# A change to a kernel

A Trainium2 kernel in raw Bass. Each change is traced through the code before it is run; then its result is given, and at the end why.

## The inputs

The reference program's inputs, by name, type and shape:

~~~text
x: float32 [100000, 128]
src: int32 [50000]
dst: int32 [50000]
edge_attr_16: float32 [50000, 16]
edge_weight: float32 [50000]
L0_gnn_Ws: float32 [3, 128, 128]
L0_gnn_bs: float32 [3, 128]
L0_gnn_gammas: float32 [3, 128]
L0_gnn_betas: float32 [3, 128]
L1_gnn_wpool1: float32 [128, 128]
L1_gnn_bpool1: float32 [128]
L1_gnn_wself1: float32 [128, 128]
L1_gnn_weve1: float32 [128, 128]
L1_gnn_wconv1: float32 [2]
L1_gnn_bconv1: float32 [1]
L1_gnn_bias1: float32 [128]
L1_gnn_wpool2: float32 [128, 128]
L1_gnn_bpool2: float32 [128]
L1_gnn_wself2: float32 [128, 128]
L1_gnn_weve2: float32 [128, 128]
L1_gnn_wconv2: float32 [2]
L1_gnn_bconv2: float32 [1]
L1_gnn_bias2: float32 [128]
L2_gnn_W1_l: float32 [128, 128]
L2_gnn_W1_r: float32 [128, 128]
L2_gnn_b1: float32 [128]
L2_gnn_W2_l: float32 [128, 128]
L2_gnn_W2_r: float32 [128, 128]
L2_gnn_b2: float32 [128]
L3_gnn_Wl: float32 [128, 128]
L3_gnn_bl: float32 [128]
L3_gnn_Wr: float32 [128, 128]
L3_gnn_br: float32 [128]
L3_gnn_We: float32 [16, 128]
L3_gnn_att: float32 [4, 32]
L3_gnn_bias: float32 [128]
L3_gnn_gamma: float32 [128]
L3_gnn_beta: float32 [128]
~~~

## The kernel

This version passes the check below. Parts that the changes do not touch are left out, as marked.

~~~python
from contextlib import ExitStack
import concourse.bass as bass
from concourse import mybir
F32 = mybir.dt.float32
I32 = mybir.dt.int32
U8 = mybir.dt.uint8
ALU = mybir.AluOpType
ACT = mybir.ActivationFunctionType
AX = mybir.AxisListType
P = 128
D = 128
T = 8
H = 4
CH = P * T
HALF = CH // 2
BN_EPS = 1e-5
# ... lines 17 to 22 stand in the diff
    def __init__(self, n_nodes, n_edges):
        self.n, self.e = n_nodes, n_edges
        self.node_chunks = -(-n_nodes // CH)
        self.edge_chunks = -(-n_edges // CH)
        self.edge_tiles = self.edge_chunks * T
        self.edges_padded = self.edge_chunks * CH
        self.node_pairs, self.edge_pairs = self.node_chunks // 2, self.edge_chunks // 2
        assert self.node_chunks % 2 == 0 and self.edge_chunks % 2 == 1 and self.edge_pairs > 2
        self.last_nodes = n_nodes - (self.node_chunks - 1) * CH
        assert self.last_nodes % T == 0 and n_nodes < FAR
        self.last_rows = self.last_nodes // T
    def rows(self, c):
        return self.last_rows if isinstance(c, int) and c == self.node_chunks - 1 else P
def used_before(c, lag):
    return not isinstance(c, int) or c >= lag
# ... lines 38 to 45 left out
def node_rows(t, c, sh):
    if isinstance(c, int) and c == sh.node_chunks - 1:
        part = t[0:sh.last_nodes, :]
    elif isinstance(c, int):
        part = t[sh.n - CH * (c + 1):sh.n - CH * c, :]
    else:
        part = t[bass.ds((sh.n - CH) - c * CH, CH), :]
    return part.rearrange("(p j) f -> p j f", j=T)
# ... lines 54 to 63 left out
    def sb(self, name, shape, dt=F32):
        return self.stack.enter_context(self.nc.sbuf_tensor(f"{self.name}_{name}", shape, dt))
# ... lines 66 to 73 left out
def spread_slots(ap, shape):
    return ap.unsqueeze(1).to_broadcast(shape)
def spread_features(ap, shape):
    return ap.unsqueeze(2).to_broadcast(shape)
# ... lines 78 to 92 left out
def load_constants(nc, a, k):
# ... lines 94 to 106 left out
    rows = {"gcn_b0": a["L0_gnn_bs"][0], "gcn_b1": a["L0_gnn_bs"][1], "gcn_b2": a["L0_gnn_bs"][2],
            "eve_b1": a["L1_gnn_bias1"], "eve_b2": a["L1_gnn_bias2"], "eve_r1": a["L1_gnn_bias1"], "eve_r2": a["L1_gnn_bias2"],
            "sage_b1": a["L2_gnn_b1"], "sage_b2": a["L2_gnn_b2"],
            "gat_b": a["L3_gnn_bias"], "blb_row": a["L3_gnn_bl"], "gat_gamma": a["L3_gnn_gamma"], "gat_beta": a["L3_gnn_beta"]}
    heads, width = a["L3_gnn_att"].shape
    with Phase(nc, "const") as ph:
# ... lines 113 to 134 left out
        with nc.Block() as block:
# ... lines 136 to 156 left out
            def _(pe):
                pe.wait_ge(loaded, 16 * len(loads))
                pe.wait_ge(ident_made, 1)
                for i, n in enumerate(turned):
# ... lines 161 to 169 left out
            def _(dve):
                for i, n in enumerate(turned):
# ... lines 172 to 208 left out
def index_tables(nc, a, k, dram, sh):
# ... lines 210 to 212 left out
    with Phase(nc, "index") as ph:
# ... lines 214 to 222 left out
        zero = ph.sb("zero", [P, sh.node_chunks * T])
# ... lines 224 to 227 left out
        filled = ph.sem("filled")
# ... lines 229 to 242 left out
        with nc.Block() as block:
            @block.gpsimd
            def _(pool):
                pool.memset(ints["src"][:, :, :], 0).then_inc(filled, 1)
                pool.memset(ints["dst"][:, :, :], FAR).then_inc(filled, 1)
                pool.memset(ints["prev"][:, :, :], -1).then_inc(filled, 1)
                pool.memset(flts["ew"][:, :, :], 0.0).then_inc(filled, 1)
                pool.memset(k["first_dst"][:, :], -1).then_inc(filled, 1)
                pool.memset(zero[:, :], 0.0).then_inc(filled, 1)
                pool.memset(no_run[:, :], 0).then_inc(filled, 1)
                pool.memset(k["edge_idx"][:, sh.edge_chunks, :, :], 0).then_inc(filled, 1)
                pool.memset(k["ready"][:, :], sh.n - 1).then_inc(filled, 1)
                pool.memset(k["dst_idx"][:, sh.edge_tiles:], 0).then_inc(filled, 1)
# ... lines 256 to 258 left out
            def _(sp):
                sp.wait_ge(filled, 10)
# ... lines 261 to 268 left out
                sp.dma_start(dram["degree"].rearrange("(p c) o -> p (c o)", p=P), zero[:, :]).then_inc(zeroed, 16)
                whole = (groups - 1) * P * P
                for i, (rows, out) in enumerate(((dst_rows, dp[1:1 + sh.edges_padded]), (ew_rows, dram["edge_ew"]),
# ... lines 272 to 278 left out
                sp.dma_start(k["ready"][0:1, 2:2 + firsts].unsqueeze(2), each, allow_slow_non_contiguous=True).then_inc(firsts_in, 16)
# ... lines 280 to 282 left out
            def _(dve):
# ... lines 284 to 294 left out
                for i, n in enumerate(order):
# ... lines 296 to 319 left out
            def _(pe):
                def turn_rows(i):
# ... lines 322 to 325 left out
                    for g, r in enumerate(rows_of):
# ... lines 327 to 329 left out
                for i, n in enumerate(order):
                    if i >= 2:
                        pe.wait_ge(in_sb, i - 1)
                    for g, r in enumerate(rows_of):
# ... lines 334 to 343 left out
def tiles_of(h):
    return range(H * h, H * h + H)
# ... lines 346 to 396 left out
class GatNodes:
    def __init__(self, ph, k, dram, sh, table, out):
        self.ph, self.k, self.sums_dram, self.sh, self.table, self.out = ph, k, dram["sums_gat"], sh, table, out
# ... lines 400 to 412 left out
    def load(self, sp, m, scattered):
        ph, sh = self.ph, self.sh
        for b in range(2):
            c = m * 2 + b
            sp.wait_ge(self.z1_done[b], m + 1)
            sp.sem_inc(ph.gate, 1)
            sp.wait_ge(self.xb_done[b], m + 1)
            sp.sem_inc(ph.gate, 1)
            sp.dma_start(self.x[b][0:sh.rows(c), :, :], node_rows(self.table, c, sh)).then_inc(self.x_in[b], 16)
        for s, n in enumerate(scattered):
            if not isinstance(n, int) or n > 0:
                sp.wait_ge(ph.scattered[s], 16 * T * n)
                sp.sem_inc(ph.gate, 1)
        for b in range(2):
            c = m * 2 + b
            sp.dma_start(self.sums[b][0:sh.rows(c), :, :], node_rows(self.sums_dram, c, sh)).then_inc(self.sums_in[b], 16)
# ... lines 429 to 433 left out
    def norm1(self, act, m, b, between=None):
        n = self.sh.rows(m * 2 + b)
        act.wait_ge(self.ln1[b].ready, m + 1)
        self.ln1[b].apply(act, self.z2[b], self.z1[b], n, 0, H)
        if between:
            between.take_root(act, m, self.k["ln_eps"])
        self.ln1[b].apply(act, self.z2[b], self.z1[b], n, H, T).then_inc(self.normed[b], 1)
    def norm2(self, act, m, b, n, between=None):
        act.wait_ge(self.ln2[b].ready, m + 1)
        act.wait_ge(self.stored[b], 16 * m + 16)
        self.ln2[b].apply(act, self.o[b], self.z2[b], n, 0, H)
        if between:
            between.take_root(act, m, self.k["ln_eps"])
        self.ln2[b].apply(act, self.o[b], self.z2[b], n, H, T).then_inc(self.out_ready[b], 1)
    def store(self, act, m, b):
        c = m * 2 + b
        act.dma_start(node_rows(self.out, c, self.sh), self.o[b][0:self.sh.rows(c), :, :]).then_inc(self.stored[b], 16)
    def store_before(self, act, m):
        act.wait_ge(self.out_ready[1], m + 1)
        act.sem_inc(self.ph.gate, 1)
        if isinstance(m, int):
# ... lines 455 to 460 left out
    def scalar(self, act, m, scattered):
# ... lines 462 to 490 left out
    def add_beta(self, dve, m, b):
        n = self.sh.rows(m * 2 + b)
        dve.tensor_tensor(self.xb[b][0:n, :, :], self.x[b][0:n, :, :], spread_slots(self.k["gat_beta"][0:n, :], [n, T, D]),
                          ALU.add).then_inc(self.xb_done[b], 1)
    def mult_gamma(self, dve, m, b):
        n = self.sh.rows(m * 2 + b)
        dve.wait_ge(self.normed[b], m + 1)
        dve.tensor_tensor(self.z2[b][0:n, :, :], self.z2[b][0:n, :, :], spread_slots(self.k["gat_gamma"][0:n, :], [n, T, D]),
# ... lines 499 to 504 left out
    def vector(self, dve, m, scattered):
# ... lines 506 to 547 left out
class Norm:
    def __init__(self, ph, name, slots, newton=False, copies=1):
# ... lines 550 to 552 left out
        self.root = ph.sb(f"{name}_root", [P, slots])
# ... lines 554 to 586 left out
    def solve_scale(self, dve, turn, copy=0):
        base, t, scale = turn * self.steps, self.tmp, self.scale[copy]
        if not self.newton:
            dve.wait_ge(self.rooted, turn + 1)
            dve.reciprocal(scale[:, :], self.root[:, :]).then_inc(self.step, 1)
# ... lines 592 to 594 left out
    def take_root(self, act, turn, eps):
        act.wait_ge(self.var_ready, turn + 1)
        act.activation(self.root[:, :], self.tmp[:, 1, :], ACT.Sqrt, bias=eps[:, 0:1], scale=1.0 / D).then_inc(self.rooted, 1)
# ... lines 598 to 603 left out
class NodePhase(Phase):
    def __init__(self, nc, name, sh, streams, out):
        super().__init__(nc, name)
        self.sh, self.streams, self.out_dram = sh, streams, out
    def __enter__(self):
# ... lines 609 to 611 left out
        self.gate = self.sem("gate")
        self.out_ready = self.sem("out_ready")
        return self
    def load_program(self, sp, free):
        def step(c, b, q):
            n = self.sh.rows(c)
            for name, src in self.streams.items():
                if used_before(c, 2):
                    for sem, per in free[name]:
                        sp.wait_ge(sem, per * (c - 1))
                        sp.sem_inc(self.gate, 1)
                sp.dma_start(self.buf[name][b][0:n, :, :], node_rows(src, c, self.sh)).then_inc(self.landed[name][b], 16)
        self.node_sweep(sp, step)
    def node_sweep(self, eng, step):
        sweep(eng, self.sh.node_chunks, self.sh.node_chunks - 1, step)
    def have(self, eng, name, b, q):
        eng.wait_ge(self.landed[name][b], 16 * q + 16)
def norm_nodes(nc, k, dram, sh, name, table, x0, out, scale_row, shift_row):
    pairs = sh.node_pairs
    with NodePhase(nc, name, sh, {"y": table, "x0": x0}, out) as ph:
# ... lines 632 to 647 left out
        with nc.Block() as block:
# ... lines 649 to 652 left out
            def _(pool):
                def step(c, b, q):
# ... lines 655 to 657 left out
                    pool.tensor_tensor(x, x, spread_slots(shift_row[0:n, :], [n, T, D]), ALU.add).then_inc(shifted, 1)
                ph.node_sweep(pool, step)
            @block.vector
            def _(dve):
                def unit(m, par):
                    for c, b, i, n in chunks(m, par):
                        ph.have(dve, "y", b, m)
                        if not isinstance(m, int) or m >= 2:
                            dve.wait_ge(ph.out_ready, c - 3)
                        dve.tensor_tensor(z[i][0:n, :, :], ph.buf["y"][b][0:n, :, :], spread_slots(scale_row[0:n, :], [n, T, D]),
# ... lines 668 to 678 left out
            def _(act):
                def unit(m, par):
                    ln.take_root(act, m, k["ln_eps"])
                    act.wait_ge(ln.ready, m + 1)
                    for c, b, i, n in chunks(m, par):
                        if not isinstance(m, int) or m >= 2:
                            act.wait_ge(stored[i], (m - par) * 8)
                        ln.apply(act, o[i], z[i], n, b * T, copy=par).then_inc(ph.out_ready, 1)
                    for c, b, i, n in chunks(m, par):
                        act.wait_ge(ph.out_ready, c + 1)
                        act.dma_start(node_rows(out, c, sh), o[i][0:n, :, :]).then_inc(stored[i], 16)
# ... lines 690 to 692 left out
def merged_sweep(eng, k, sh, edge_unit, node_unit, first_behind=2):
    full, last = sh.edge_pairs, sh.node_pairs - 1
    def ready(j):
        at = slice(j, j + 1) if isinstance(j, int) else bass.ds(j, 1)
        return eng.value_load(k["ready"][0:1, at], min_val=0, max_val=last)
    def nodes(first, end, scattered):
        with eng.If(first < end):
            with eng.Fori(first, end) as m:
                node_unit(m, scattered)
# ... lines 702 to 705 left out
    def unit(par, q):
        j = 2 * q + par
        edge_unit(j, par, q, 4, 4 if not isinstance(j, int) or j else 0)
# ... lines 709 to 729 left out
class Conv(Phase):
    def __init__(self, nc, name, k, dram, sh, table, sums, out, streams, turn_banks, out_banks, fill=None, wide=D):
        super().__init__(nc, name)
        self.fill_table, self.fill_row = fill if fill else (None, None)
        self.wide = wide
        self.k, self.dram, self.sh, self.table, self.out_dram, self.streams = k, dram, sh, table, out, streams
        self.node_sums, self.turn_banks, self.out_banks = sums, turn_banks, out_banks
    def __enter__(self):
        super().__enter__()
        self.rows = [self.sb(f"rows{b}", [P, T, self.wide]) for b in range(4)]
# ... lines 740 to 742 left out
        self.gate = self.sem("gate")
        self.slots = self.sem("slots")
        self.gathered = [self.sem(f"gathered{b}") for b in range(4)]
        self.scattered = [self.sem(f"scattered{b}") for b in range(4)]
# ... lines 747 to 761 left out
        self.filled = self.sem("filled")
# ... lines 763 to 769 left out
    def pool_program(self, pool):
        sh, k = self.sh, self.k
        nodes_end = pool.to_reg(sh.n - 1)
        def copy_indices(c, s):
            pool.tensor_copy(self.idx[s][:, :], k["edge_idx"][:, bass.ds(c, 1), :, :].rearrange("p o a t -> p (o a t)")).then_inc(self.slots, 1)
        def gather(c, s):
            b = s % 4
            if used_before(c, 4):
                pool.wait_ge(self.e_turned, 2 * c - 6)
                pool.sem_inc(self.gate, 1)
                if self.wide > D:
                    pool.wait_ge(self.src_taken, c - 3)
                    pool.sem_inc(self.gate, 1)
            pool.wait_ge(self.slots, c + 1)
            pool.sem_inc(self.gate, 1)
            for t in range(T):
                pool.indirect_dma_start(self.rows[b][:, t, :], None, self.table[:, :],
                                        bass.IndirectOffsetOnAxis(self.idx[s][:, t:t + 1], 0)).then_inc(self.gathered[b], 16)
        def scatter(c, s):
            b = s % 4
            pool.wait_ge(self.e_out_read, 2 * c + 2)
            pool.sem_inc(self.gate, 1)
            for t in range(T):
                pool.indirect_dma_start(self.node_sums[:, :], bass.IndirectOffsetOnAxis(self.idx[s][:, T + t:T + t + 1], 0),
                                        self.result[b][:, t, :], None, bounds_check=nodes_end,
                                        oob_is_err=False).then_inc(self.scattered[b], 16)
        def step(q, s):
            c = 8 * q + s
            if not isinstance(c, int) or c + 2 < sh.edge_chunks:
                if used_before(c, 6):
                    pool.wait_ge(self.scattered[(s + 2) % 4], (2 * q + ((s - 6) // 4 + 1)) * (16 * T))
                    pool.sem_inc(self.gate, 1)
# ... lines 802 to 817 left out
        for b in range(4):
            pool.wait_ge(self.scattered[b], 16 * T * ((sh.edge_chunks + 3 - b) // 4))
    def turn_half(self, pe, j, par, q, i, free):
# ... lines 821 to 825 left out
        for n in range(H):
            mm = pe.transpose(bank[:, n * P:(n + 1) * P], self.rows[b][:, H * (i % 2) + n, 0:D], self.k["ident"][:, :])
        mm.then_inc(self.e_turned, 1)
    def multiply_half(self, pe, j, i, lhs, weight):
# ... lines 830 to 832 left out
        for n in range(H):
            mm = pe.matmul(bank[:, n * D:(n + 1) * D], lhs[:, n * P:(n + 1) * P], weight[:, :], start=True, stop=True)
        mm.then_inc(self.e_multiplied, 1)
    def result_half(self, par, i):
        return self.result[2 * par + i // 2][:, H * (i % 2):H * (i % 2) + H, :]
    def edge_out(self, i):
        return self.e_out[i % self.out_banks][:, :].rearrange("p (t f) -> p t f", f=D)
    def result_free(self, eng, par, q, i):
        if i % 2 == 0 and (not isinstance(q, int) or q >= 1):
            eng.wait_ge(self.scattered[2 * par + i // 2], 16 * T * q)
    def load_nodes(self, sp, m, scattered):
        for name in sorted(self.streams, key=lambda name: name == "sums"):
            for b in range(2):
                c = m * 2 + b
                if name == "y":
                    sp.wait_ge(self.nodes_turned, 2 * m + b + 1)
                    sp.sem_inc(self.gate, 1)
                if name in self.used:
                    sp.wait_ge(self.used[name], 2 * m + b + 1)
                    sp.sem_inc(self.gate, 1)
                if name == "sums" and b == 0:
                    for s, n in enumerate(scattered):
                        if not isinstance(n, int) or n > 0:
                            sp.wait_ge(self.scattered[s], 16 * T * n)
                            sp.sem_inc(self.gate, 1)
                sp.dma_start(self.buf[name][b][0:self.sh.rows(c), :, :],
                             node_rows(self.streams[name], c, self.sh)).then_inc(self.landed[name][b], 16)
        if self.fill_table is not None:
            for b in range(2):
                c = m * 2 + b
                n = self.sh.rows(c)
                sp.dma_start(node_rows(self.fill_table, c, self.sh),
                             spread_slots(self.fill_row[0:n, :], [n, T, D])).then_inc(self.filled, 16)
    def all_filled(self, sp):
        if self.fill_table is not None:
            sp.wait_ge(self.filled, 16 * self.sh.node_chunks)
    def have(self, eng, name, m, b):
        eng.wait_ge(self.landed[name][b], 16 * m + 16)
    def turn_nodes(self, pe, m):
        for i in range(4):
# ... lines 873 to 876 left out
            for t in range(H):
                mm = pe.transpose(self.n_turn[i % 2][:, t * P:t * P + n], self.buf["y"][i // 2][0:n, H * (i % 2) + t, :],
                                  self.k["ident"][0:n, 0:n])
            mm.then_inc(self.n_turned, 1)
    def multiply_nodes(self, pe, m, weight, between=None):
        for i in range(4):
# ... lines 883 to 887 left out
            for t in range(H):
# ... lines 889 to 910 left out
    def store_before(self, act, m, out):
        act.wait_ge(self.finished, 2 * m + 2)
        act.sem_inc(self.gate, 1)
        if isinstance(m, int):
# ... lines 915 to 921 left out
    def store_pair(self, act, m, out):
        for b in range(2):
            c = m * 2 + b
            act.dma_start(node_rows(self.out_dram, c, self.sh), out[b][0:self.sh.rows(c), :, 0:D]).then_inc(self.stored[b], 16)
# ... lines 926 to 932 left out
def scan_start(eng, done, states, g, i):
    if isinstance(g, int) and g == 0:
# ... lines 935 to 937 left out
class GcnEdges:
    def __init__(self, ph, weight, bias, scale_shift):
        self.ph, self.weight, self.bias, self.scale_shift = ph, weight, bias, scale_shift
# ... lines 941 to 956 left out
    def sync(self, sp, j, par, q, halves, back):
        for b in range(halves // 2):
            if not isinstance(j, int) or j >= 1:
                sp.wait_ge(self.weighted, 4 * j + 2 * b - 2)
                sp.sem_inc(self.ph.gate, 1)
            sp.dma_start(self.w_all[b][:, :], self.weights[bass.ds(j * (2 * CH) + b * CH, CH)].partition_broadcast(P)).then_inc(self.w_in[b], 16)
# ... lines 963 to 977 left out
    def take_src_dinv(self, act, j, par, q, halves):
        for b in range(halves // 2):
            act.wait_ge(self.ph.gathered[2 * par + b], 16 * T * q + 16 * T)
            act.activation(self.src_dinv[:, bass.ds(j * (2 * T) + b * T, T)], self.ph.rows[2 * par + b][:, :, D], ACT.Copy).then_inc(self.ph.src_taken, 1)
# ... lines 982 to 999 left out
        ph, ss = self.ph, self.scale_shift
# ... lines 1001 to 1010 left out
        ph, g = self.ph, 4 * j + i
# ... lines 1012 to 1022 left out
    def vector(self, dve, j, par, q, halves, back):
        ph = self.ph
# ... lines 1025 to 1027 left out
        if back:
            wait_from(dve, ph.e_out_read, 4 * j - 4)
            dve.tensor_copy(self.scales[:, 0:back * H], ph.k["dinv_slot"][:, bass.ds((j - 1) * (2 * T), back * H)]).then_inc(self.scales_set, 1)
        for i in range(4):
# ... lines 1032 to 1038 left out
            if i < halves:
                dve.wait_ge(self.weighted, g + 1)
                start = scan_start(dve, self.summed, self.sums, g, i)
                dve.tensor_tensor_scan(self.sums[:, i, :], ph.k["same_run"][:, bass.ds(j * (4 * HALF) + i * HALF, HALF)],
# ... lines 1043 to 1045 left out
def result_of_tiles(dve, ph, par, q, i, scales, bias):
    par, q = before(par, q)
    ph.result_free(dve, par, q, i)
    for t in range(H):
        ins = dve.scalar_tensor_tensor(out=ph.result_half(par, i)[:, t, :], in0=ph.edge_out(i)[:, t, :],
                                       scalar=scales[:, i * H + t:i * H + t + 1], in1=bias[:, :], op0=ALU.mult, op1=ALU.add)
    ins.then_inc(ph.e_out_read, 1)
class EveEdges:
    def __init__(self, ph, no):
        k = ph.k
        self.ph = ph
# ... lines 1057 to 1069 left out
        ph = self.ph
# ... lines 1071 to 1095 left out
    def scalar(self, act, j, par, q, halves, back):
        ph = self.ph
# ... lines 1098 to 1110 left out
        def begin(i):
            g = 4 * j + i
            wait_from(act, self.lo_done, g - 1)
            act.sem_inc(ph.gate, 1)
            act.activation(self.begin[:, i % 2, :], ph.k["same_run"][:, bass.ds(j * (4 * HALF) + i * HALF, HALF)], ACT.Copy,
# ... lines 1116 to 1128 left out
    def vector(self, dve, j, par, q, halves, back):
        ph = self.ph
        def result(jj, p, n, i):
            dve.wait_ge(ph.e_multiplied, 4 * jj + i + 1)
            ph.result_free(dve, p, n, i)
            dve.tensor_tensor(ph.result_half(p, i), ph.edge_out(i), spread_slots(self.bias[:, :], [P, H, D]), ALU.add).then_inc(ph.e_out_read, 1)
# ... lines 1135 to 1139 left out
        def scans(i):
# ... lines 1141 to 1144 left out
            dve.tensor_tensor_scan(self.hi[:, i % 2, :], ph.k["same_run"][:, bass.ds(j * (4 * HALF) + i * HALF, HALF)], self.pT[:, i % 2, :],
# ... lines 1146 to 1167 left out
class SageEdges:
    def __init__(self, ph, weight, bias):
        self.ph, self.weight, self.bias = ph, weight, bias
# ... lines 1171 to 1186 left out
    def vector(self, dve, j, par, q, halves, back):
        ph = self.ph
        if back:
            wait_from(dve, ph.e_out_read, 4 * j - 4)
            dve.tensor_copy(self.scales[:, 0:back * H], ph.k["inv_count"][:, bass.ds((j - 1) * (2 * T), back * H)]).then_inc(self.scales_set, 1)
        for i in range(4):
# ... lines 1193 to 1197 left out
            if i < halves:
                dve.wait_ge(ph.e_turned, g + 1)
                start = scan_start(dve, self.summed, self.sums, g, i)
                dve.tensor_tensor_scan(self.sums[:, i, :], ph.k["same_run"][:, bass.ds(j * (4 * HALF) + i * HALF, HALF)],
                                       ph.e_turn[i % ph.turn_banks][:, :], start, ALU.mult, ALU.add).then_inc(self.summed, 1)
class GcnNodes:
    def __init__(self, ph, no, scale_shift, next_scale_shift, as_rows):
        self.ph, self.no, self.scale_shift, self.next_ss, self.as_rows = ph, no, scale_shift, next_scale_shift, as_rows
# ... lines 1206 to 1226 left out
    def tensor(self, pe, m, scattered):
        ph = self.ph
# ... lines 1229 to 1237 left out
    def tensor_end(self, pe):
        last = self.ph.sh.node_chunks - 2
# ... lines 1240 to 1245 left out
    def scalar(self, act, m, scattered):
        ph = self.ph
# ... lines 1248 to 1250 left out
        ph = self.ph
# ... lines 1252 to 1260 left out
    def vector(self, dve, m, scattered):
        ph, k = self.ph, self.ph.k
        dve.wait_ge(ph.n_out_read, 4 * m + 2)
        for b in range(2):
            n = ph.sh.rows(m * 2 + b)
            column = bass.ds((ph.sh.node_chunks - 1) - m * 2 - b, 1)
# ... lines 1267 to 1271 left out
        for i in range(4):
# ... lines 1273 to 1280 left out
            for t in range(H):
                tt = H * (i % 2) + t
# ... lines 1283 to 1293 left out
    def vector_end(self, dve):
        ph, k, sh = self.ph, self.ph.k, self.ph.sh
        gamma, beta = k[f"gamma{self.no}"], k[f"beta{self.no}"]
        mean, sq, var, m2, root = (self.small[:, i:i + 1] for i in range(5))
        ss, step, gram = self.next_ss, self.bn_step, self.gram
        dve.wait_ge(self.gram_done, sh.node_chunks + 3)
# ... lines 1300 to 1309 left out
        rsqrt(dve, root, var, sq, self.root_step, 0)
        dve.tensor_tensor(ss[:, 0:1], root, gamma[:, :], ALU.mult).then_inc(step, 1)
# ... lines 1312 to 1316 left out
        if self.last:
# ... lines 1318 to 1321 left out
            dve.wait_ge(self.gram_done, sh.node_chunks + 5)
# ... lines 1323 to 1325 left out
class LinearNodes:
    def __init__(self, ph, weight, finish):
        self.ph, self.weight, self.finish = ph, weight, finish
# ... lines 1329 to 1337 left out
    def tensor(self, pe, m, scattered):
# ... lines 1339 to 1349 left out
    def vector(self, dve, m, scattered):
        ph = self.ph
# ... lines 1352 to 1361 left out
        for i in range(4):
            b = i // 2
            n = ph.sh.rows(m * 2 + b)
            half = slice(H * (i % 2), H * (i % 2) + H)
# ... lines 1366 to 1396 left out
    def scalar(self, act, m, scattered):
# ... lines 1398 to 1400 left out
        ph = self.ph
# ... lines 1402 to 1415 left out
    k, sh = ph.k, ph.sh
# ... lines 1417 to 1442 left out
def gcn_conv(nc, k, dram, sh, name, no, table, x0, out, scale_shift, next_scale_shift, as_rows=None, fill=None):
# ... lines 1444 to 1448 left out
    with Conv(nc, name, k, dram, sh, gathered, sums, out, streams, turn_banks=2, out_banks=1, fill=fill, wide=wide) as ph:
        run_conv(nc, ph, GcnEdges(ph, k[f"gcn{no}"], k[f"gcn_b{no}"], scale_shift),
                 GcnNodes(ph, no, scale_shift, next_scale_shift, as_rows))
def eve_conv(nc, k, dram, sh, name, no, table, out, finish, x0=None, fill=None):
    sums = dram["sums_eve%d" % no]
    streams = {"y": table, "sums": sums} | ({"x0": x0} if x0 is not None else {})
    with Conv(nc, name, k, dram, sh, table, sums, out, streams, turn_banks=1, out_banks=1, fill=fill) as ph:
        run_conv(nc, ph, EveEdges(ph, no), LinearNodes(ph, k[f"self{no}"], finish))
def sage_conv(nc, k, dram, sh, name, no, table, out, finish, x0=None, fill=None):
    sums = dram["sums_sage%d" % no]
    streams = {"y": table, "sums": sums} | ({"x0": x0} if x0 is not None else {})
    with Conv(nc, name, k, dram, sh, table, sums, out, streams, turn_banks=2, out_banks=2, fill=fill) as ph:
        run_conv(nc, ph, SageEdges(ph, k[f"sage_l{no}"], k[f"sage_b{no}"]), LinearNodes(ph, k[f"sage_r{no}"], finish))
class Degrees(Phase):
    def __init__(self, nc, k, dram, sh, x, out, fill):
        super().__init__(nc, "deg")
        self.k, self.dram, self.sh, self.x_dram, self.out_dram = k, dram, sh, x, out
        self.fill_table, self.fill_row = fill
    def __enter__(self):
        super().__enter__()
        tiles = self.sh.edge_tiles
        self.pairs = [self.sb(f"pairs{b}", [2, 2 * CH]) for b in range(2)]
        self.sums = [self.sb(f"sums{b}", [2, CH]) for b in range(2)]
        self.both_tab = self.sb("both_tab", [P, tiles, 2])
        self.e_lift, self.e_pos, self.e_root, self.e_inv = (self.sb(n, [P, tiles]) for n in ("e_lift", "e_pos", "e_root", "e_inv"))
        self.deg_slot = [self.sb(f"deg_slot{b}", [P, T]) for b in range(4)]
        self.place_slot = [self.sb(f"place_slot{b}", [P, T], I32) for b in range(8)]
# ... lines 1476 to 1483 stand in the diff
        self.summed, self.turned = self.sem("summed"), self.sem("turned")
        self.deg_ready, self.counts_ready, self.place_set = self.sem("deg_ready"), self.sem("counts_ready"), self.sem("place_set")
        self.scattered = [self.sem(f"scattered{b}") for b in range(4)]
        self.e_lifted, self.e_rooted, self.e_step = self.sem("e_lifted"), self.sem("e_rooted"), self.sem("e_step")
        self.x_in, self.deg_in, self.stored = self.pair("x_in"), self.pair("deg_in"), self.pair("stored")
        self.deg_read, self.lifted, self.rooted = self.sem("deg_read"), self.sem("lifted"), self.sem("rooted")
        self.inverted, self.dinv_ready = self.sem("inverted"), self.sem("dinv_ready")
        self.low_scaled, self.high_scaled = self.pair("low_scaled"), self.pair("high_scaled")
        self.filled = self.sem("filled")
        return self
    def grant(self, pool):
        pool.sem_inc(self.deg_read, 1)
        for b in range(2):
            pool.sem_inc(self.low_scaled[b], 1)
            pool.sem_inc(self.high_scaled[b], 1)
            pool.sem_inc(self.stored[b], 16)
    def pool_program(self, pool):
        sh, k = self.sh, self.k
        nodes_end = pool.to_reg(sh.n - 1)
        def copy_places(c, s):
            pool.tensor_copy(self.place_slot[s][:, :], k["edge_idx"][:, bass.ds(c, 1), 1, :].rearrange("p o t -> p (o t)")).then_inc(self.place_set, 1)
        def step(q, s):
            c, b = 8 * q + s, s % 4
            if not isinstance(c, int) or c + 2 < sh.edge_chunks:
                if used_before(c, 6):
                    pool.wait_ge(self.scattered[(s + 2) % 4], (2 * q + ((s - 6) // 4 + 1)) * (16 * T))
                    pool.sem_inc(self.gate, 1)
                copy_places(c + 2, (s + 2) % 8)
            pool.wait_ge(self.place_set, c + 1)
            pool.sem_inc(self.gate, 1)
            pool.wait_ge(self.deg_ready, c + 1)
            pool.sem_inc(self.gate, 1)
            for t in range(T):
                pool.indirect_dma_start(self.dram["degree"][:, :], bass.IndirectOffsetOnAxis(self.place_slot[s][:, t:t + 1], 0),
                                        self.deg_slot[b][:, t:t + 1], None, bounds_check=nodes_end,
                                        oob_is_err=False).then_inc(self.scattered[b], 16)
# ... lines 1520 to 1529 left out
        for b in range(4):
            pool.wait_ge(self.scattered[b], 16 * T * ((sh.edge_chunks + 3 - b) // 4))
    def sync(self, sp, j, par, q, halves, back):
        n = halves * HALF
        if n == 0:
            return
        if used_before(j, 2):
            sp.wait_ge(self.summed, 2 * j - 2)
            sp.sem_inc(self.gate, 1)
        sp.dma_start(self.k["same_run"][:, bass.ds(j * (2 * CH), n)],
                     self.dram["run_mask"][bass.ds(j * (2 * CH), n)].partition_broadcast(P)).then_inc(self.mask_in[par], 16)
# ... lines 1541 to 1546 stand in the diff
            sp.sem_inc(self.gate, 1)
# ... lines 1548 to 1566 stand in the diff
            pe.wait_ge(self.summed, c + 1)
            pe.sem_inc(self.gate, 1)
            if used_before(c, 2):
                pe.wait_ge(self.counts_ready, c - 1)
                pe.sem_inc(self.gate, 1)
            for t in range(T):
                mm = pe.transpose(self.sums_bank[i][:, t, :], self.sums[i][:, t * P:(t + 1) * P], self.k["ident"][0:2, 0:2])
            mm.then_inc(self.turned, 1)
    def scan(self, dve, j, par, q, i):
# ... lines 1576 to 1584 left out
        dve.tensor_tensor_scan(self.sums[i][:, :], self.k["same_run"][0:2, bass.ds(c * CH, CH)],
                               self.pairs[par][:, i * CH:(i + 1) * CH], start, ALU.mult, ALU.add).then_inc(self.summed, 1)
    def take_sums(self, dve, j, par, q, i):
        c, slot = 2 * j + i, 2 * par + i
        dve.wait_ge(self.turned, c + 1)
        if not isinstance(q, int) or q >= 1:
            dve.wait_ge(self.scattered[slot], 16 * T * q)
        dve.tensor_copy(self.deg_slot[slot][:, :], self.sums_bank[i][:, :, 0]).then_inc(self.deg_ready, 1)
        dve.tensor_copy(self.both_tab[:, bass.ds(c * T, T), :], self.sums_bank[i][:, :, :]).then_inc(self.counts_ready, 1)
    def vector_start(self, dve):
        for b in range(2):
# ... lines 1596 to 1601 stand in the diff
                self.take_sums(dve, j - 1, *before(par, q), i)
            if i < halves // 2:
                self.scan(dve, j, par, q, i)
        if halves == 0:
            self.edge_factors(dve)
    def edge_factors(self, dve):
        k, deg = self.k, self.both_tab[:, :, 0]
        dve.wait_ge(self.counts_ready, self.sh.edge_chunks)
        dve.tensor_scalar(self.e_lift[:, :], deg, 1.0, 1e-12, ALU.add, ALU.max).then_inc(self.e_lifted, 1)
        dve.tensor_scalar(self.e_pos[:, :], deg, 1.0, 0.0, ALU.add, ALU.is_gt).then_inc(self.e_step, 1)
# ... lines 1612 to 1618 left out
            act.wait_ge(self.e_lifted, 1)
            act.activation(self.e_root[:, :], self.e_lift[:, :], ACT.Sqrt).then_inc(self.e_rooted, 1)
    def node_scalar(self, act, m, scattered):
        sh = self.sh
        act.wait_ge(self.lifted, m + 1)
        act.activation(self.root[:, :, :], self.lift[:, :, :], ACT.Sqrt).then_inc(self.rooted, 1)
        act.wait_ge(self.dinv_ready, m + 1)
        for b in range(2):
# ... lines 1627 to 1633 stand in the diff
            c = m * 2 + b
            act.wait_ge(self.low_scaled[b], m + 2)
            act.sem_inc(self.gate, 1)
# ... lines 1637 to 1648 stand in the diff
            dve.wait_ge(self.low_scaled[b], m + 1)
        dve.wait_ge(self.inverted, m + 1)
        dve.wait_ge(self.deg_read, m + 2)
        dve.tensor_tensor(self.dinv[:, :, :], self.inv[:, :, :], self.pos[:, :, :], ALU.mult).then_inc(self.dinv_ready, 1)
        dve.wait_ge(self.dinv_ready, m + 1)
        for b in range(2):
            n = sh.rows(m * 2 + b)
# ... lines 1656 to 1663 stand in the diff
def degrees(nc, k, dram, sh, x, out, fill):
    with Degrees(nc, k, dram, sh, x, out, fill) as ph:
        with nc.Block() as block:
            @block.gpsimd
            def _(pool):
                ph.grant(pool)
# ... lines 1670 to 1691 stand in the diff
    def __init__(self, nc, name, a, k, dram, sh, table):
        super().__init__(nc, name)
        self.k, self.sh, self.table, self.attr_dram = k, sh, table, a["edge_attr_16"]
        self.node_sums = dram["sums_gat"]
        self.heads, self.width = a["L3_gnn_att"].shape
        self.n_attr = self.attr_dram.shape[1]
        self.real = sh.e - (sh.edge_chunks - 1) * CH
    def __enter__(self):
# ... lines 1700 to 1712 left out
        self.inv_den = [self.sb(f"inv_den{i}", [P, H, self.heads]) for i in range(2)]
# ... lines 1714 to 1717 left out
        self.gate, self.slots = self.sem("gate"), self.sem("slots")
        self.gathered = [self.sem(f"gathered{b}") for b in range(4)]
        self.scattered = [self.sem(f"scattered{b}") for b in range(4)]
# ... lines 1721 to 1734 left out
    def den_part(self, s):
        return self.small_ps[:, s * H * self.heads:(s + 1) * H * self.heads]
    def pool_program(self, pool):
        sh, k = self.sh, self.k
        nodes_end = pool.to_reg(sh.n - 1)
        dst_idx = k["dst_idx"][:, :].rearrange("p (c t) -> p c t", t=T)
        def copy_indices(c, s):
            pool.tensor_copy(self.idx[s][:, 0:2 * T], k["edge_idx"][:, bass.ds(c, 1), :, :].rearrange("p o a t -> p (o a t)")).then_inc(self.slots, 1)
            pool.tensor_copy(self.idx[s][:, 2 * T:3 * T], dst_idx[:, bass.ds(c, 1), :].rearrange("p o t -> p (o t)")).then_inc(self.slots, 1)
        def gather(c, s):
            b = s % 4
            if used_before(c, 4):
                pool.wait_ge(self.turned, 2 * c - 6)
                pool.sem_inc(self.gate, 1)
            pool.wait_ge(self.slots, 2 * c + 2)
            pool.sem_inc(self.gate, 1)
            for t in range(T):
                for rows, at in ((self.src_rows, t), (self.dst_rows, 2 * T + t)):
                    pool.indirect_dma_start(rows[b][:, t, :], None, self.table[:, :],
                                            bass.IndirectOffsetOnAxis(self.idx[s][:, at:at + 1], 0)).then_inc(self.gathered[b], 16)
        def scatter(c, s):
            b = s % 4
            pool.wait_ge(self.result_ready, 2 * c + 2)
            pool.sem_inc(self.gate, 1)
            for t in range(T):
                pool.indirect_dma_start(self.node_sums[:, :], bass.IndirectOffsetOnAxis(self.idx[s][:, T + t:T + t + 1], 0),
                                        self.result[b][:, t, :], None, bounds_check=nodes_end,
                                        oob_is_err=False).then_inc(self.scattered[b], 16)
        def step(q, s):
            c = 8 * q + s
            if not isinstance(c, int) or c + 2 < sh.edge_chunks:
                if used_before(c, 6):
                    pool.wait_ge(self.scattered[(s + 2) % 4], (2 * q + ((s - 6) // 4 + 1)) * (16 * T))
                    pool.sem_inc(self.gate, 1)
# ... lines 1769 to 1784 left out
        for b in range(4):
            pool.wait_ge(self.scattered[b], 16 * T * ((sh.edge_chunks + 3 - b) // 4))
    def sync(self, sp, j, par, q, halves, back):
        sh, ea = self.sh, self.attr_dram
        for b in range(halves // 2):
            c = 2 * j + b
            if not isinstance(j, int) or j >= 1:
                sp.wait_ge(self.turned, 4 * j + 2 * b - 2)
                sp.sem_inc(self.gate, 1)
            if isinstance(c, int) and c == sh.edge_chunks - 1:
# ... lines 1795 to 1797 left out
            else:
                part = ea[bass.ds((sh.e - CH) - c * CH, CH), :]
                sp.dma_start(self.attr[b][:, :, :], part.rearrange("(t p) d -> p t d", p=P)).then_inc(self.attr_in[b], 16)
    def tensor(self, pe, j, par, q, halves, back):
        k = self.k
        def turn(i):
# ... lines 1804 to 1807 left out
            if i % 2 == 0:
                last = isinstance(j, int) and 2 * j + i // 2 == self.sh.edge_chunks - 1
# ... lines 1810 to 1812 left out
            for n, t in enumerate(tiles_of(i % 2)):
# ... lines 1814 to 1820 left out
        def project(i):
# ... lines 1822 to 1829 left out
            for n, t in enumerate(tiles_of(i % 2)):
                mm = pe.matmul(self.pre_ps[:, n * P:(n + 1) * P], k["gat_e"][:, T - 1 - t, :], self.attrT[i // 2][:, :],
                               start=False, stop=n == H - 1)
# ... lines 1833 to 1840 left out
        def value(i):
# ... lines 1842 to 1846 left out
            pe.matmul(self.val_ps[:, :].rearrange("p (t e) -> p t e", e=P), k["blb_row"][0:1, :],
                      spread_slots(k["ones"][0:1, :], [1, H, P]), start=False, stop=True).then_inc(self.val_mm, 1)
        def turn_back(i):
# ... lines 1850 to 1854 left out
            for n in range(H):
# ... lines 1856 to 1858 left out
            for n in range(H):
# ... lines 1860 to 1881 left out
    def scalar(self, act, j, par, q, halves, back):
# ... lines 1883 to 1902 left out
        def begin(i):
# ... lines 1904 to 1907 left out
            act.sem_inc(self.gate, 1)
            act.activation(self.begin[i % 2][:, :], k["same_run"][:, bass.ds((j - 1) * (2 * CH) + i * HALF, HALF)], ACT.Copy,
# ... lines 1910 to 1935 left out
    def vector(self, dve, j, par, q, halves, back):
# ... lines 1937 to 1964 left out
        def sums(i):
# ... lines 1966 to 1968 left out
            go_on = (lambda z: 0.0 if isinstance(g, int) and g == 0 else z[1 - s][:, HALF - 1:HALF])
# ... lines 1970 to 1981 left out
        def divide(i):
# ... lines 1983 to 1987 left out
            inv = self.inv_den[s]
            dve.wait_ge(self.out_turned, g + 1)
            wait_from(dve, self.result_ready, g - 1)
            dve.tensor_scalar(inv[:, :, :].rearrange("p t a -> p (t a)"), self.den_part(s), 1e-16, None, ALU.add).then_inc(self.guarded, 1)
            dve.wait_ge(self.guarded, 2 * g + 1)
            dve.reciprocal(inv[:, :, :], inv[:, :, :]).then_inc(self.guarded, 1)
            dve.wait_ge(self.guarded, 2 * g + 2)
            if i % 2 == 0 and (not isinstance(n, int) or n >= 1):
                dve.wait_ge(self.scattered[slot], 16 * T * n)
            dve.tensor_tensor(self.result[slot][:, H * (i % 2):H * (i % 2) + H, :].rearrange("p t (a w) -> p (t a) w", w=self.width),
                              self.out_ps[:, :].rearrange("p (t w) -> p t w", w=self.width),
                              spread_features(inv[:, :, :].rearrange("p t a -> p (t a)"), [P, H * self.heads, self.width]),
# ... lines 2000 to 2040 left out
def build(nc, a, out):
    sh = Shapes(a["x"].shape[0], a["src"].shape[0])
    nodes_padded = sh.node_chunks * CH
# ... lines 2044 to 2047 left out
    dram = {f"sums_{n}": scratch(f"sums_{n}", [sh.n, D]).ap() for n in bias_of} | {
            "degree": scratch("degree", [nodes_padded, 1]).ap(),
# ... lines 2050 to 2055 left out
    with ExitStack() as ctx:
# ... lines 2057 to 2081 left out
        keep("dinv_sq", [P, sh.node_chunks, T], stack=early)
# ... lines 2083 to 2114 left out
~~~

## The check

Each version is built for the chip and then run in the instruction-level simulator with its race detector on. The run must end, and the outputs must be finite and agree with the reference within bounds. A version can fail by a data race, a semaphore race, a deadlock, NaN or inf, wrong values, a read of memory that it has not written, or a refusal by the build. The simulator fills memory that was never written with NaN and refuses most reads of bytes that still belong to an earlier tile. The race detector takes semaphore waits and drains, with what follows from them, as order. Queue order serves between TensorE's matmuls and transposes, except in the row-tile case below; on another engine it does not order a compute instruction's write after an earlier compute instruction's read, whatever the distance. It also counts as data races, when nothing orders them, two engines on one PSUM bank and 32-partition quadrant, reads included; two matmuls from different row tiles of one tiling mode into one bank and quadrant; and two Pool instructions in which different Q7 cores both read or both write the same 16 partitions, the cores being counted from each operand's start partition. A wait on an engine's compute instruction covers its earlier compute instructions. Most reads of SBUF or PSUM bytes last written under another tensor's name are refused, padding included.

## Change 1, to the kernel above

~~~diff
--- before.py
+++ after.py
@@ -17,6 +17,7 @@
 LN_EPS = 1e-5
 BIG = 3.0e38
 FAR = 1 << 20
+LOW = 2
 PACE = 2
 WIDE = D + 4
 class Shapes:
@@ -1476,8 +1477,8 @@
         self.sums_bank = [self.ps(f"sums_bank{b}", [P, T, 2]) for b in range(2)]
         self.x = [self.sb(f"x{b}", [P, T, D]) for b in range(2)]
         self.xs = [self.sb(f"xs{b}", [P, T, WIDE]) for b in range(2)]
-        self.deg, self.lift, self.pos, self.root, self.inv, self.dinv = (
-            self.sb(n, [P, 2, T]) for n in ("deg", "lift", "pos", "root", "inv", "dinv"))
+        self.deg = self.sb("deg", [P, self.sh.node_chunks, T])
+        self.lift, self.pos, self.root, self.inv, self.dinv = (self.sb(n, [P, 2, T]) for n in ("lift", "pos", "root", "inv", "dinv"))
         self.gate = self.sem("gate")
         self.constants_set = self.sem("constants_set")
         self.mask_in, self.ew_in = self.pair("mask_in"), self.pair("ew_in")
@@ -1541,6 +1542,14 @@
         sp.dma_start(self.pairs[par][0:1, 0:n], self.dram["edge_ew"][bass.ds(j * (2 * CH), n)].partition_broadcast(1)).then_inc(self.ew_in[par], 16)
     def load(self, sp, m, scattered):
         sh = self.sh
+        for s, n in enumerate(scattered):
+            if not isinstance(n, int) or n > 0:
+                sp.wait_ge(self.scattered[s], 16 * T * n)
+                sp.sem_inc(self.gate, 1)
+        for b in range(2):
+            c = m * 2 + b
+            sp.dma_start(self.deg[0:sh.rows(c), bass.ds(c, 1), :].rearrange("p o t -> p (o t)").unsqueeze(2),
+                         node_rows(self.dram["degree"], c, sh)).then_inc(self.deg_in[b], 16)
         for b in range(2):
             c = m * 2 + b
             sp.wait_ge(self.low_scaled[b], m + 1)
@@ -1548,19 +1557,6 @@
             sp.wait_ge(self.high_scaled[b], m + 1)
             sp.sem_inc(self.gate, 1)
             sp.dma_start(self.x[b][0:sh.rows(c), :, :], node_rows(self.x_dram, c, sh)).then_inc(self.x_in[b], 16)
-        for s, n in enumerate(scattered):
-            if not isinstance(n, int) or n > 0:
-                sp.wait_ge(self.scattered[s], 16 * T * n)
-                sp.sem_inc(self.gate, 1)
-        sp.wait_ge(self.deg_read, m + 1)
-        sp.sem_inc(self.gate, 1)
-        for b in range(2):
-            c = m * 2 + b
-            sp.dma_start(self.deg[0:sh.rows(c), b, :].unsqueeze(2), node_rows(self.dram["degree"], c, sh)).then_inc(self.deg_in[b], 16)
-        for b in range(2):
-            c = m * 2 + b
-            n = sh.rows(c)
-            sp.dma_start(node_rows(self.fill_table, c, sh), spread_slots(self.fill_row[0:n, :], [n, T, D])).then_inc(self.filled, 16)
     def tensor(self, pe, j, par, q, halves, back):
         for i in range(halves // 2):
             c = 2 * j + i
@@ -1596,6 +1592,7 @@
             dve.memset(self.pairs[b][:, :], 1.0).then_inc(self.constants_set, 1)
         for b in range(2):
             dve.memset(self.xs[b][:, :, :], 0.0).then_inc(self.constants_set, 1)
+        dve.memset(self.deg[:, :, :], 0.0).then_inc(self.constants_set, 1)
     def vector(self, dve, j, par, q, halves, back):
         for i in range(2):
             if i < back // 2:
@@ -1627,7 +1624,7 @@
             n = sh.rows(m * 2 + b)
             act.wait_ge(self.x_in[b], 16 * m + 16)
             act.wait_ge(self.stored[b], 16 * m + 16)
-            for t in range(H):
+            for t in range(LOW):
                 ins = act.activation(self.xs[b][0:n, t, 0:D], self.x[b][0:n, t, :], ACT.Copy, scale=self.dinv[0:n, b, t:t + 1])
             ins.then_inc(self.low_scaled[b], 1)
         for b in range(2):
@@ -1637,12 +1634,17 @@
             act.wait_ge(self.high_scaled[b], m + 2)
             act.sem_inc(self.gate, 1)
             act.dma_start(node_rows(self.out_dram, c, sh), self.xs[b][0:sh.rows(c), :, :]).then_inc(self.stored[b], 16)
+        for b in range(2):
+            c = m * 2 + b
+            n = sh.rows(c)
+            act.dma_start(node_rows(self.fill_table, c, sh), spread_slots(self.fill_row[0:n, :], [n, T, D])).then_inc(self.filled, 16)
     def node_vector(self, dve, m, scattered):
         sh, k = self.sh, self.k
         for b in range(2):
             dve.wait_ge(self.deg_in[b], 16 * m + 16)
-        dve.tensor_scalar(self.lift[:, :, :], self.deg[:, :, :], 1.0, 1e-12, ALU.add, ALU.max).then_inc(self.lifted, 1)
-        dve.tensor_scalar(self.pos[:, :, :], self.deg[:, :, :], 1.0, 0.0, ALU.add, ALU.is_gt).then_inc(self.deg_read, 1)
+        deg = self.deg[:, bass.ds(m * 2, 2), :]
+        dve.tensor_scalar(self.lift[:, :, :], deg, 1.0, 1e-12, ALU.add, ALU.max).then_inc(self.lifted, 1)
+        dve.tensor_scalar(self.pos[:, :, :], deg, 1.0, 0.0, ALU.add, ALU.is_gt).then_inc(self.deg_read, 1)
         dve.wait_ge(self.rooted, m + 1)
         dve.reciprocal(self.inv[:, :, :], self.root[:, :, :]).then_inc(self.inverted, 1)
         for b in range(2):
@@ -1656,8 +1658,8 @@
             dve.wait_ge(self.x_in[b], 16 * m + 16)
             dve.wait_ge(self.stored[b], 16 * m + 16)
             dve.tensor_copy(self.xs[b][0:n, :, D], self.dinv[0:n, b, :])
-            dve.tensor_tensor(self.xs[b][0:n, H:T, 0:D], self.x[b][0:n, H:T, :],
-                              spread_features(self.dinv[0:n, b, H:T], [n, H, D]), ALU.mult).then_inc(self.high_scaled[b], 1)
+            dve.tensor_tensor(self.xs[b][0:n, LOW:T, 0:D], self.x[b][0:n, LOW:T, :],
+                              spread_features(self.dinv[0:n, b, LOW:T], [n, T - LOW, D]), ALU.mult).then_inc(self.high_scaled[b], 1)
         for b in range(2):
             column = bass.ds((sh.node_chunks - 1) - m * 2 - b, 1)
             dve.tensor_tensor(k["dinv_sq"][:, column, :].rearrange("p o t -> p (o t)"), self.dinv[:, b, :], self.dinv[:, b, :], ALU.mult)
@@ -1670,22 +1672,22 @@
                 ph.pool_program(pool)
             @block.sync
             def _(sp):
-                sp.wait_ge(ph.constants_set, 4)
+                sp.wait_ge(ph.constants_set, 5)
                 merged_sweep(sp, k, sh, lambda *u: ph.sync(sp, *u), lambda *u: ph.load(sp, *u), first_behind=3)
-                sp.wait_ge(ph.filled, 16 * sh.node_chunks)
             @block.tensor
             def _(pe):
                 merged_sweep(pe, k, sh, lambda *u: ph.tensor(pe, *u), None)
             @block.scalar
             def _(act):
-                act.wait_ge(ph.constants_set, 4)
+                act.wait_ge(ph.constants_set, 5)
                 merged_sweep(act, k, sh, lambda *u: ph.scalar(act, *u), lambda *u: ph.node_scalar(act, *u), first_behind=3)
                 for b in range(2):
                     act.wait_ge(ph.stored[b], 16 * sh.node_pairs + 16)
+                act.wait_ge(ph.filled, 16 * sh.node_chunks)
             @block.vector
             def _(dve):
                 ph.vector_start(dve)
-                dve.wait_ge(ph.constants_set, 4)
+                dve.wait_ge(ph.constants_set, 5)
                 merged_sweep(dve, k, sh, lambda *u: ph.vector(dve, *u), lambda *u: ph.node_vector(dve, *u), first_behind=3)
                 dve.wait_ge(ph.e_step, 4)
 class GatConv(Phase):
~~~

### Trace

1. The diff, in order.
   - `LOW = 2` is a new constant.
   - `self.deg` grows from `[P, 2, T]` to `[P, node_chunks, T]`; lift, pos, root, inv and dinv keep their shape.
   - `load`: scattered waits and degree DMAs (into column `c`, `deg_in[b]`) move in front of the x waits. The `deg_read` wait goes, and the fill DMAs leave SP.
   - `vector_start`: a memset of `deg`, a fifth `constants_set` increment.
   - `node_scalar`: ScalarE scales slots 0..1, not 0..3, and issues the fill DMAs (`filled`).
   - `node_vector`: reads `deg[:, ds(m*2, 2), :]`; VectorE scales slots 2..7.
   - `degrees`: constant waits go from 4 to 5, and the `filled` wait moves to ScalarE.

2. Constants. Two `pairs` memsets, two `xs` memsets and one for `deg` make 5. SP, ScalarE and VectorE each wait for 5, so the wait needs every increment. The degree DMA writes `deg` only after SP's wait, so memset and DMA are ordered. No other waiter on this semaphore is printed.

3. Who writes each byte of `deg` before `node_vector` reads it? Pair m reads columns 2m and 2m+1. The load writes `c = 2m + b`: columns 0,1 at m=0, and 2,3 at m=1. In the last pair, column node_chunks-1 gets `last_rows` partitions from DRAM, and the others hold 0.0 from the memset. Lift is then max(1, 1e-12), so the root is finite. The DMA destination goes `[n,1,8]` to `[n,8]` to `[n,8,1]`, matching the `[n,8,1]` view of `degree`. Partitions stay in dim 0. Shapes close.

4. The LOW split. ScalarE writes `xs[b][0:n, t, 0:D]` for t=0,1; VectorE writes `LOW:T`, six slots, with a factor view of `[n, 6, D]`. The copy to column D covers all eight slots. The pieces are disjoint and complete, and both scaled semaphores are still waited for before the store. Values are unchanged.

5. Moved fill. ScalarE issues `dma_start`, which is a legal HWDGE issuer. Two fills per pair over node_pairs pairs make 16 * node_chunks, and the final wait asks for that full total. Many fills in flight share `filled`, but only the total is waited for, so no partial sum matters. The source `fill_row` is a constant and its step of 0 is on the source side. This closes.

6. The removed `sp.wait_ge(self.deg_read, m + 1)`: does it also carry the overwrite protection for VectorE's scratch? Before, SP waited for `high_scaled` of pair m-1 ahead of the degree DMA, so VectorE's `deg_in` wait also proved its own reads of `dinv` into `xs` from m-1 finished. Now the degree DMA precedes that wait. VectorE still does `dve.wait_ge(self.deg_read, m + 2)` before writing `dinv`. Values at m=0: one grant plus one from `pos`, 2. At m=1: 1 + 2 = 3. The wait needs the `pos` instruction of pair m, which follows all of pair m-1 on VectorE, and a wait on an engine's compute instruction covers its earlier compute instructions. ScalarE's reads of `dinv` are covered by `low_scaled[b] >= m + 1`. `pos` is protected by the earlier `dinv_ready` wait, and `lift` by `rooted`. These close.

7. `deg` as a buffer: pair m+1 writes columns 2m+2 and 2m+3, while VectorE reads 2m and 2m+1. There is no overwrite hazard in bytes, so as buffer protection the removed wait was indeed unnecessary.

8. The same wait had a second effect: what limits how many DMAs are in flight on `deg_in[b]`? In the old order, load m waited for `deg_read >= m + 1`, the grant plus `pos` of pairs 0..m-1. `pos` of m-1 runs after `dve.wait_ge(self.deg_in[b], 16 * m)`, so the degree DMA of m-1 had fully landed before that of m was issued.
   New order, b=0, two pairs in succession:
   - load 0: degree DMA 0 is issued (`deg_in[0]` goes 0 to 16), then `low_scaled[0] >= 1` and `high_scaled[0] >= 1` are met by the pool grants, and x DMA 0 is issued;
   - load 1: scattered waits (same counts inside one `Fori` of `nodes`), then degree DMA 1 is issued (another +16 on `deg_in[0]`).
   SP has waited for nothing that follows the landing of degree DMA 0.

9. Does the wait for the x buffers supply the order? At load m it asks for `low_scaled[b] >= m + 1`, the grant plus pairs 0..m-1. It proves degree DMA m-1 landed, but it stands after degree DMA m is issued. Degree DMA m+1 follows it with only pair m-1 proven. In a middle trip, m=4, DMA 4 and DMA 5 can both be in flight; `deg_in[0]` has a proven value of 64 and both add to it. VectorE's wait for pair 4 is 80. DMA 4 might supply 9 and DMA 5 supply 7.

10. Does queue order separate the two? The Trainium skill's page "DMA: Bandwidth & Descriptors" says completion is not FIFO per issuing engine, and that two DMAs in flight on one semaphore let the later one's early engine increments meet the earlier one's wait. Both degree DMAs being on SP's queue therefore settles nothing.

11. Do the scattered waits or edge units separate them? Inside the printed `nodes` loop, `scattered` is the same for every m, so trip m+1 repeats waits already met. No edge unit lies between two trips. Even across units, SP's `summed >= 2*j - 2` reaches only scans of pair j-2, before recent node work on VectorE. The rest of `merged_sweep` is left out, but the printed loop body suffices whenever it makes two trips.

12. Is `x_in[b]` exposed likewise? No: x DMA m is issued after both scaled semaphores prove pair m-1, which had waited for `x_in`. Only `deg_in` lost this property.

13. Weighing. The operands, memset, LOW split, fills and VectorE scratch close. The `deg_in[b]` wait of 16m+16 can be met by increments of DMA m and DMA m+1 mixed, after which VectorE may read columns not landed. The missing order exists on every schedule of consecutive pairs; the stale read is its possible consequence, and a data race is the second candidate. The forecast is a semaphore race on `deg_in`.

Verdict before the run: it fails with a semaphore race (chance of passing: 10 in 100).

### Result

The version failed with a semaphore race.

~~~text
SemaphoreRace: SP (I-839) increments semaphore 120:deg_deg_in0 from 16 to 32 and is not ordered after DVE (I-2096)'s wait for it >= 16, which can be met by SP (I-839) (incremented it to 16) and also by this update: on hardware the wait may pass after either.
~~~

## Trying a fix

Step 8 found this. SP's I-839, the degree DMA taking `deg_deg_in0` from 16 to 32, is pair 1's; DVE's I-2096 waits for pair 0's 16. The removed `deg_read` wait ordered them. It returns ahead of the degree DMAs, still before the x waits.

~~~diff
--- before.py
+++ after.py
@@ -1543,4 +1543,6 @@
     def load(self, sp, m, scattered):
         sh = self.sh
+        sp.wait_ge(self.deg_read, m + 1)
+        sp.sem_inc(self.gate, 1)
         for s, n in enumerate(scattered):
             if not isinstance(n, int) or n > 0:
~~~

The wait for `m + 1` counts the grant and `pos` of pairs 0 to m-1. The last of these follows VectorE's waits on both `deg_in` semaphores for pair m-1, so one wait covers both values of b. At m=0 the grant alone meets it, so no cycle arises. `x_in` and `stored` keep their order. What remains is a second fault behind the first, likely only in left-out sweep lines. Chance of passing: 92 in 100.

The patched version passed the check.

The run confirms that the restored wait removes the reported race and uncovers no other; the patched version was not run on a chip. The patch cures the fault. It gives up issuing a pair's degree DMAs before VectorE's `pos` of the pair before; a wait by SP on `deg_in[b]` for `16 * m` would order enough by the rule, but was not run. The wide `deg` and the place ahead of the x waits remain.

## Why change 1 failed

The rule is in the message, and in the Trainium skill's page "DMA: Bandwidth & Descriptors": two DMAs in flight on one semaphore can fill each other's count, and stale data was observed on trn2. Before the change, the `deg_read` wait and the x waits both stood ahead of the degree DMAs. A chip can be harmed: VectorE may read degree columns before they land (not run for this kernel).

The trace in hindsight. The forecast was right, and by the true cause. Step 8 decided it, by asking what else the removed `deg_read` wait ordered. Step 9 showed that the x waits come too late, and step 10 ruled out queue order. The values 64 and 80 at m = 4 hold when recounted.

Step 11 rested partly on left-out lines of `merged_sweep`. The message's single SP instruction for both increments fits its reading of two trips of one loop. The result settles that nothing unseen orders the first two trips. The data race named as second candidate in step 13 was not reported. The patched version restores the order whose lack would allow it.

To carry over. When a wait is removed or a DMA moved ahead of one because its buffer now has a separate place per trip, check also that the next DMA's increment of the semaphore is ordered after each reader's wait for the previous one, or after the increments which that wait counts.
